# A change to a kernel

A Trainium2 kernel in raw Bass. Each change is traced through the code before it is run; then its result is given, and at the end why.

## The inputs

From the reference program:

~~~python
kernel_name = 'mk_seq_postln_d1_jaxref_r8_549e9b'
_drawn_inputs = setup_inputs
def setup_inputs(seed: int=0):
    np.random.seed(seed)
    _w = jnp.asarray
    def _L0_attn_setup():
        import jax, jax.numpy as jnp
        import numpy as np
        HEAD_NUM = 16
        NEG_BIG = 1000000.0
        key = jax.random.key(seed)
        ks = jax.random.split(key, 5)
        E = 128
        B, S = (1, 512)
        x = jax.random.normal(ks[0], (B, S, E), dtype=jnp.float32)
        W1 = jax.random.normal(ks[1], (E, 3 * E), dtype=jnp.float32) * (1.0 / np.sqrt(E))
        b1 = jax.random.normal(ks[2], (3 * E,), dtype=jnp.float32) * 0.02
        Wp = jax.random.normal(ks[3], (E, E), dtype=jnp.float32) * (1.0 / np.sqrt(E))
        bp = jax.random.normal(ks[4], (E,), dtype=jnp.float32) * 0.02
        return {'x': x, 'W1': W1, 'b1': b1, 'Wp': Wp, 'bp': bp}
    _L0_attn_in = _L0_attn_setup()
    def _L0_ffn_setup():
        import jax, jax.numpy as jnp
        import numpy as np
        DIM = 128
        def _reference_tuple_inner(x, W_r, W_k, W_v, mu_r, mu_k):
            B, T, C = x.shape
            x_prev = jnp.concatenate([jnp.zeros((B, 1, C), x.dtype), x[:, :-1, :]], axis=1)
            xr = mu_r * x + (1.0 - mu_r) * x_prev
            xk = mu_k * x + (1.0 - mu_k) * x_prev
            r = jax.nn.sigmoid(jnp.einsum('btc,dc->btd', xr, W_r))
            k = jnp.einsum('btc,dc->btd', xk, W_k)
            k_act = jnp.square(jax.nn.relu(k))
            out = r * jnp.einsum('btc,dc->btd', k_act, W_v)
            new_state = x[:, -1, :]
            return (out, new_state)
        key = jax.random.key(seed)
        ks = jax.random.split(key, 6)
        B, T, C = (8, 256, DIM)
        x = jax.random.normal(ks[0], (B, T, C), dtype=jnp.float32)
        s = 1.0 / np.sqrt(C)
        W_r = jax.random.uniform(ks[1], (C, C), jnp.float32, -s, s)
        W_k = jax.random.uniform(ks[2], (C, C), jnp.float32, -s, s)
        W_v = jax.random.uniform(ks[3], (C, C), jnp.float32, -s, s)
        mu_r = jax.random.uniform(ks[4], (C,), jnp.float32)
        mu_k = jax.random.uniform(ks[5], (C,), jnp.float32)
        return {'x': x, 'W_r': W_r, 'W_k': W_k, 'W_v': W_v, 'mu_r': mu_r, 'mu_k': mu_k}
    _L0_ffn_in = _L0_ffn_setup()
    _d = {'L0_attn_x': _L0_attn_in['x'], 'L0_attn_W1': _L0_attn_in['W1'], 'L0_attn_b1': _L0_attn_in['b1'], 'L0_attn_Wp': _L0_attn_in['Wp'], 'L0_attn_bp': _L0_attn_in['bp'], 'L0_ffn_W_r': _L0_ffn_in['W_r'], 'L0_ffn_W_k': _L0_ffn_in['W_k'], 'L0_ffn_W_v': _L0_ffn_in['W_v'], 'L0_ffn_mu_r': _L0_ffn_in['mu_r'], 'L0_ffn_mu_k': _L0_ffn_in['mu_k']}
    _x0 = _d['L0_attn_x']
    _d['L0_attn_x'] = jax.random.normal(jax.random.fold_in(jax.random.key(seed), 1), (16, 512, 128), dtype=_x0.dtype)
    del _x0
    return _d
def setup_inputs(seed=0):
    import zlib
    import numpy as np
    out = dict(_drawn_inputs(seed))
    spreads = {}
    factors = {'L0_attn_b1': 3.065, 'L0_attn_bp': 2.784, 'L0_ffn_W_r': 3.182, 'L0_ffn_mu_r': 6.298}
    for name, (base, spread) in spreads.items():
        noise = np.random.default_rng([zlib.crc32(name.encode()), seed]).standard_normal(out[name].shape)
        drawn = base * np.exp(spread * noise) if base else spread * noise
        out[name] = jnp.asarray(drawn.astype(out[name].dtype))
    for name, factor in factors.items():
        out[name] = (out[name] * factor).astype(out[name].dtype)
    return out
~~~

## The kernel

This version passes the check below. Parts that the changes do not touch are left out, as marked.

~~~python
from contextlib import ExitStack
import concourse.bass as bass
from concourse import mybir
F32 = mybir.dt.float32
BF16 = mybir.dt.bfloat16
ACT = mybir.ActivationFunctionType
ALU = mybir.AluOpType
AX_X = mybir.AxisListType.X
P = 128
BATCH, SEQ, E = 16, 512, 128
HEADS, DH = 16, 8
PAIRS = HEADS // 2
BLK = 128
HROWS = 64
QBLK = 64
NQBLK = SEQ // QBLK
TT = SEQ // P
CHUNKS = 5
GROUPS = 2 * CHUNKS
BANKS = 3
QUARTET = 4
TERMS = 6 * DH
MROWS = 2
PARTS = 3
SLOTS = 6
COPIES = ((0, PARTS), (PARTS, 2), (PARTS + 2, 1))
MAXIMA = QUARTET * NQBLK
LOADED = 16 * 2 * 2
EPS = 1e-5
MASKED = -1e30
SCALE = DH ** -0.5
C_IDENT, C_DUP, C_MASK, C_END = 0, 128, 256, 320
OFFSET = {"X": 3, "A": 2, "S": 1, "T": 0, "D": -1, "E": -2, "F": -3}
FIRST_STEP, LAST_STEP = -3, 17
SPARE_USES = {
    ("X", "xT"): (6, 1),
    ("A", "q"): (0, 1), ("A", "k"): (1, 1),
    ("S", "v"): (9, 0), ("S", "max0"): (6, 0),
    ("T", "max1"): (1, 0), ("T", "sums0"): (8, 1),
    ("D", "sums1"): (2, 0), ("D", "attnT"): (3, 0), ("D", "project"): (4, 0), ("D", "hT"): (8, 0),
    ("E", "key"): (2, 1), ("E", "gate"): (5, 0), ("E", "value"): (7, 0),
}
LATE = ("T", "D", "E", "F")
EARLY_OPS = (("k", 0), ("xT", 1))
LEAD = 0
def bank(n):
    return n % BANKS
def bank_free(n):
    return n - BANKS + 1
def active(stage, b):
    return 0 <= b + OFFSET[stage] < BATCH
def before(stage, b):
    return min(max(b + OFFSET[stage], 0), BATCH)
def late(b, g):
    t = GROUPS * b + g + LEAD
    return t // GROUPS, t % GROUPS
FINISHED = {("project", BATCH - 1), ("hT", BATCH - 1), ("key", BATCH - 1), ("gate", BATCH - 1), ("value", BATCH - 1),
            ("gate", BATCH - 2), ("value", BATCH - 2)}
MOVED = {("sums1", BATCH - 1): (1, 1), ("attnT", BATCH - 1): (2, 1), ("key", BATCH - 2): (2, 0)}
# ... lines 60 to 62 left out
    return 1 if (use, n) in EARLY_OPS else 0
def spare_order():
    order = {}
    for b in range(FIRST_STEP, LAST_STEP + 1):
        for g in range(GROUPS):
            for place in range(2):
                due = [(stage, use, frame) for (stage, use), at in SPARE_USES.items()
                       for frame, fg in [late(b, g) if stage in LATE else (b, g)]
                       if MOVED.get((use, before(stage, frame)), at) == (fg, place) and active(stage, frame)]
                assert len(due) <= 1, due
                order[b, g, place] = [(stage, use, before(stage, frame)) for stage, use, frame in due
                                      if (use, before(stage, frame)) not in FINISHED]
    return order
ORDER = spare_order()
def shifted(b, g, by):
    at = GROUPS * b + g + by
    return at // GROUPS, at % GROUPS, 0
def spare_counts():
    counts, used = {}, {}
    for uses in ORDER.values():
        for _, use, n in uses:
            k = spare_bank(use, n)
            counts[use, n] = used.get(k, 0)
            used[k] = counts[use, n] + 1
    return counts
COUNTS = spare_counts()
# ... lines 89 to 95 left out
def max_chunk(c):
    wide = SEQ - QBLK * c
    if c in (0, CHUNKS - 1):
        return [(NQBLK - 1 - c, 0, wide)]
    return [(NQBLK - 1 - c, 0, wide), (c - 1, wide, SEQ - wide)]
def half_of(i, hh):
    return hh ^ (i % 2)
def block_program(nc, x, W1, b1, Wp, bp, Wr, Wk, Wv, mu_r, mu_k, consts, out):
    with ExitStack() as ctx:
        def sb(name, shape, dt=F32):
            return ctx.enter_context(nc.sbuf_tensor(name, shape, dt))
        def ps(name, shape):
            return ctx.enter_context(nc.psum_tensor(name, shape, F32))
        def sem(name):
            return ctx.enter_context(nc.semaphore(name))
        cst = sb("cst", [P, C_END])
        ident = cst[:, C_IDENT:C_IDENT + P]
        dup = sb("dup", [P, P], BF16)
        qmask = sb("qmask", [P, 2, QBLK], BF16)
        w1 = sb("w1", [E, 3 * E])
        w1p = sb("w1p", [E, 3, E])
        wff = sb("wff", [E, 3, E])
        wffT = sb("wffT", [E, 3, E])
        wp = sb("wp", [E, E])
        bp_row = sb("bp_row", [1, E])
        ones = sb("ones", [1, P])
        one_rows = sb("one_rows", [MROWS, SEQ], BF16)
        bias = sb("bias", [P, 2 * E])
        vcol = sb("vcol", [E, 1])
        mus = sb("mus", [P, 2])
        half_power = sb("half_power", [P, TT])
        xa = sb("xa", [P, TT, E])
        xT = sb("xT", [P, BANKS, SEQ])
        qk_rest = sb("qk_rest", [P, 2, SEQ])
        qk_parts = sb("qk_parts", [P, 2 * (SLOTS - 1), SEQ], BF16)
# ... lines 131 to 140 left out
        attnT = sb("attnT", [E, SEQ])
# ... lines 142 to 149 left out
        hT = sb("hT", [P, SEQ + 1])
# ... lines 151 to 154 left out
        ksq = sb("ksq", [P, SEQ])
        gate = sb("gate", [P, SEQ])
# ... lines 157 to 166 left out
        tps = ps("tps", [P, BANKS, SEQ])
        sps = ps("sps", [P, BANKS, SEQ])
        ops = ps("ops", [P, SEQ])
        spare = ps("spare", [P, SEQ])
        d_parts = nc.dram_tensor("d_parts", (2, 2, 2, PAIRS, DH, SLOTS, SEQ), BF16, kind="Internal").ap()
        d_max = nc.dram_tensor("d_max", (2, MROWS, 2, MAXIMA, QBLK), BF16, kind="Internal").ap()
        w1_in = sem("w1_in")
        consts_in = sem("consts_in")
        biases_in = sem("biases_in")
        weights_in = sem("weights_in")
# ... lines 177 to 179 left out
        setup_pe = sem("setup_pe")
        setup_act = sem("setup_act")
        setup_dve = sem("setup_dve")
        armed = sem("armed")
        xa_in = sem("xa_in")
        xres_in = sem("xres_in")
        spare_written = [sem("spare_written"), sem("ops_written"), sem("sps_written")]
        spare_read = [sem("spare_read"), sem("ops_read"), sem("sps_read")]
# ... lines 188 to 222 left out
        finish = {name: sem("finish_" + name) for name in (
            "project", "y", "stats", "moments", "rstd", "h", "hT", "hT_copied", "step", "mix_k", "mix_r", "key", "relu",
            "ksq", "gate", "gate_copied", "value", "gated", "z", "stats2", "moments2", "rstd2", "result")}
        gate_written = sem("gate_written")
        gate_copied = sem("gate_copied")
        value_written = sem("value_written")
        gated_done = sem("gated_done")
        def wait(eng, semaphore, value):
            if value > 0:
                eng.wait_ge(semaphore, value)
        def is_written(eng, use, n, taken=None):
            if 0 <= n < BATCH and spare_bank(use, n) != taken:
                eng.wait_ge(spare_written[spare_bank(use, n)], COUNTS[use, n] + 1)
        def is_read(eng, use, n, taken=None):
            if 0 <= n < BATCH and spare_bank(use, n) != taken:
                eng.wait_ge(spare_read[spare_bank(use, n)], COUNTS[use, n] + 1)
        def part(i, t):
            return qk_parts[:, t if i == 0 else 2 * PARTS - 1 - t, :]
        spares = [spare, ops, sps[:, 0]]
        def run_steps(step):
            for b in range(FIRST_STEP, LAST_STEP + 1):
                step(b)
        block = ctx.enter_context(nc.Block())
        LAST = BATCH - 1
        HALF = SEQ // 2
        first_banks = [spare, sps[:, 1]]
        gate_banks = [tps[:, 0], tps[:, 1]]
        value_banks = [tps[:, 2], sps[:, 2]]
        def tiles_of(half):
            return range(2 * half, 2 * half + 2)
        def load_operand(queue, par, half, qk_i, hh):
            prs = slice(QUARTET * half, QUARTET * half + QUARTET)
            r = HROWS * hh
            queue.dma_start((qop, kop)[qk_i][r:r + TERMS, par, prs, :],
                            d_parts[par, qk_i, hh, prs].rearrange("p d s n -> (d s) p n")).then_inc(ops_in[half], 16)
        def parts_apart(w):
            apart = SLOTS - w
            return qk_parts[:, 0:2 * apart].rearrange("r (k t) n -> r k t n", k=2)[:, :, 0:w]
        @block.sync
        def _(sp):
            sp.dma_start(xa[:], x[0].rearrange("(t p) e -> p t e", p=P)).then_inc(xa_in, 16)
            sp.dma_start(cst[:], consts).then_inc(consts_in, 16)
            sp.dma_start(w1[:], W1).then_inc(w1_in, 16)
            for dst, src in (
                (wp[:], Wp),
                (wff[:, 0, :], Wr), (wff[:, 1, :], Wk), (wff[:, 2, :], Wv),
                (bp_row[:], bp.rearrange("(o n) -> o n", o=1)),
                (mus[:, 0:1], mu_r.rearrange("(n o) -> n o", o=1)),
                (mus[:, 1:2], mu_k.rearrange("(n o) -> n o", o=1)),
            ):
                sp.dma_start(dst, src).then_inc(weights_in, 16)
            def load_max(par, half, count):
                wait(sp, max_split, count + 1)
                sp.dma_start(d_max[half].rearrange("i h r q -> r i h q"),
                             negmax_parts[:].rearrange("r i (h q) -> r i h q", h=2)).then_inc(max_out, 16)
                wait(sp, max_out, 16 * (count + 1))
                for hh in range(2):
                    r = HROWS * hh + TERMS
                    for odd in range(2):
                        sp.dma_start(qop[r:r + MROWS, par, QUARTET * half + odd:QUARTET * half + QUARTET:2, :],
                                     d_max[half, :, half_of(odd, hh)].rearrange(
                                         "i (p o a) q -> o i p (a q)", o=2, a=NQBLK)[odd])\
                            .then_inc(max_in[half], 16)
            def step(b):
# ... lines 287 to 296 left out
                        load_operand(sp, other, 1, 1, hh)
                if active("T", b):
                    load_max(par, 1, 2 * before("T", b) + 1)
                if active("X", b) and before("X", b) > 0:
                    is_written(sp, "xT", before("X", b) - 1)
                    sp.dma_start(xa[:], x[b + OFFSET["X"]].rearrange("(t p) e -> p t e", p=P)).then_inc(xa_in, 16)
                if active("A", b) and before("A", b) == 0:
                    for i in range(2):
                        sp.wait_ge(qk_split, i + 1)
# ... lines 306 to 340 left out
        @block.tensor
        def _(pe):
            def setup_rest():
                pe.wait_ge(weights_in, 16 * 7)
                for i in range(3):
                    last = nc.tensor.transpose(tps[:, 0, E * i:E * i + E], wff[:, i, :], ident)
                last.then_inc(setup_pe, 1)
                pe.wait_ge(biases_in, 16 * 5)
                nc.tensor.matmul(tps[:, 1, 0:E], ones[:], bp_row[:], start=True, stop=False)
                nc.tensor.matmul(tps[:, 1, 0:E], bias[:, 2:3].to_broadcast([E, P]), wp[:], start=False, stop=True)\
                    .then_inc(setup_pe, 1)
            def rowmax_transpose(spare, par, half):
                src = rowmax[:, par, QUARTET * half:QUARTET * half + QUARTET, :].rearrange("p a b -> p (a b)")
                return nc.tensor.transpose(spare[0:MAXIMA, 0:P], src, ident)
            def tokens_by_weights(spare, tokensT, weights):
                for t in range(TT):
                    last = nc.tensor.matmul(spare[:, P * t:P * t + P], tokensT[:, P * t:P * t + P], weights,
                                            start=True, stop=True)
                return last
            def spare_use(use, n):
                k, par = spare_bank(use, n), n % 2
                spare = spares[k]
                wait(pe, spare_read[k], COUNTS[use, n])
                if k == 2:
                    pe.wait_ge(s_reduced, 4 * GROUPS * BATCH)
                if use == "xT":
                    wait(pe, xa_in, 16 * (n + 1))
                    if n == 0:
                        pe.wait_ge(consts_in, 16)
                    for t in range(TT):
                        last = nc.tensor.transpose(spare[:, P * t:P * t + P], xa[:, t, :], ident)
                elif use in ("q", "k"):
                    is_read(pe, "xT", n, k)
                    if n == 0:
                        pe.wait_ge(setup_dve, "qk".index(use) + 1)
                    last = nc.tensor.matmul(spare[:], w1p[:, "qk".index(use), :], xT[:, n % BANKS], start=True, stop=True)
                elif use == "v":
                    is_read(pe, "xT", n, k)
                    if n == 0:
                        pe.wait_ge(setup_dve, 3)
                    last = tokens_by_weights(spare, xT[:, n % BANKS], w1p[:, 2, :])
                elif use == "max0":
                    wait(pe, s_reduced, 4 * GROUPS * n + 2 * GROUPS)
                    last = rowmax_transpose(spare, par, 0)
                elif use == "max1":
                    wait(pe, s_reduced, 4 * GROUPS * (n + 1))
                    last = rowmax_transpose(spare, par, 1)
                elif use in ("sums0", "sums1"):
                    half = int(use[-1])
                    wait(pe, o_copied, 2 * n + half + 1)
                    for t in range(TT):
                        last = nc.tensor.transpose(spare[:, P * t:P * t + P], osum[:, half, P * t:P * t + P], ident)
                elif use == "attnT":
                    is_read(pe, "sums0", n, k)
                    is_read(pe, "sums1", n, k)
                    for t in range(TT):
                        last = nc.tensor.transpose(spare[:, P * t:P * t + P],
                                                   attn[:, t].rearrange("q h d -> q (h d)"), ident)
                elif use == "project":
                    is_read(pe, "attnT", n, k)
                    last = tokens_by_weights(spare, attnT, wp[:])
                elif use == "hT":
                    wait(pe, h_done, n + 1)
                    for t in range(TT):
                        last = nc.tensor.transpose(spare[:, P * t:P * t + P], h[:, par, t, :], ident)
                elif use == "key":
                    wait(pe, mixed_done, 2 * n + 1)
                    last = nc.tensor.matmul(spare[:], wffT[:, 1, :], mixed[:, 1, :], start=True, stop=True)
                elif use == "gate":
                    wait(pe, mixed_done, 2 * n + 2)
                    last = tokens_by_weights(spare, mixed[:, 0, :], wffT[:, 0, :])
                elif use == "value":
                    wait(pe, ksq_done, n + 1)
                    last = tokens_by_weights(spare, ksq, wffT[:, 2, :])
                last.then_inc(spare_written[k], 1)
            def t_chunks(batch, g, i):
                n, par = 4 * GROUPS * batch + 4 * g + i, batch % 2
                half, c = divmod(g, CHUNKS)
                if n == 0:
                    pe.wait_ge(setup_act, 2)
                    pe.wait_ge(kop_ones, 16 * 2)
                if c == 0 and i == 0:
                    wait(pe, max_in[half], 64 * (batch + 1))
                wait(pe, exp_done, bank_free(n + 1))
                chunks = [exp_chunk(c, i), exp_chunk(c, i + 1)]
                for j in range(len(chunks[0])):
                    for k in range(2):
                        t, hh, a, off, w = chunks[k][j]
                        pair = QUARTET * half + t
                        r = slice(HROWS * hh, HROWS * hh + TERMS + MROWS)
                        last = nc.tensor.matmul(tps[:, bank(n + k), off:off + w],
                                                kop[r, par, pair, BLK * a:BLK * a + BLK],
                                                qop[r, par, pair, BLK * a:SEQ], start=True, stop=True)
                        if j == len(chunks[0]) - 1:
                            last.then_inc(t_done, 1)
            def s_masks(batch, g, i):
                n = 4 * GROUPS * batch + 4 * g + i
                half, c = divmod(g, CHUNKS)
                wait(pe, s_reduced, bank_free(n + 1))
                if n == 0:
                    pe.wait_ge(setup_dve, 4)
                blocks = max_chunk(c)
                for k in range(2):
                    r = slice(HROWS * k, HROWS * k + QBLK)
# ... lines 445 to 511 left out
            def by_weights(bank, half, tokensT, weights):
                for i, t in enumerate(tiles_of(half)):
                    last = nc.tensor.matmul(bank[:, P * i:P * i + P], tokensT[:, P * t:P * t + P], weights,
                                            start=True, stop=True)
                return last
            is_read(pe, "attnT", LAST)
            for half in range(2):
                by_weights(first_banks[half], half, attnT, wp[:]).then_inc(finish["project"], 1)
            wait(pe, mixed_done, 2 * LAST)
            tokens_by_weights(sps[:, 2], mixed[:, 0, :], wffT[:, 0, :]).then_inc(gate_written, 1)
            wait(pe, ksq_done, LAST)
            tokens_by_weights(sps[:, 0], ksq, wffT[:, 2, :]).then_inc(value_written, 1)
            for half in range(2):
                pe.wait_ge(finish["h"], half + 1)
                for i, t in enumerate(tiles_of(half)):
                    last = nc.tensor.transpose(first_banks[half][:, P * i:P * i + P], h[:, LAST % 2, t, :], ident)
                last.then_inc(finish["hT"], 1)
            def finish_key(half):
                pe.wait_ge(finish["mix_k"], half + 1)
                nc.tensor.matmul(first_banks[half][:, 0:HALF], wffT[:, 1, :],
                                 mixed[:, 1, HALF * half:HALF * half + HALF], start=True, stop=True)\
                    .then_inc(finish["key"], 1)
            def finish_gate(half):
                pe.wait_ge(finish["mix_r"], half + 1)
                by_weights(gate_banks[half], half, mixed[:, 0, :], wffT[:, 0, :]).then_inc(finish["gate"], 1)
            def finish_value(half):
                pe.wait_ge(finish["ksq"], half + 1)
                if half == 1:
                    pe.wait_ge(gate_copied, 1)
                by_weights(value_banks[half], half, ksq, wffT[:, 2, :]).then_inc(finish["value"], 1)
            finish_key(0)
            finish_gate(0)
            finish_key(1)
            finish_value(0)
            finish_gate(1)
            finish_value(1)
        @block.scalar
        def _(act):
            for i in range(2):
                for hh in range(2):
                    act.dma_start(bias[HROWS * hh:HROWS * hh + HROWS, i:i + 1],
                                  b1.rearrange("(p h i d o) -> h i p d o", h=2, i=3, d=DH, o=1)[hh, i])\
                        .then_inc(biases_in, 16)
            act.dma_start(bias[:, 2:3], b1.rearrange("(a i d o) -> i a d o", i=3, d=DH, o=1)[2]).then_inc(biases_in, 16)
            act.wait_ge(ones_ready, 1)
            for hh in range(2):
                r = HROWS * hh + TERMS
                act.dma_start(kop[r:r + MROWS].rearrange("r a p n -> r (a p) n"),
                              one_rows[:].unsqueeze(1).to_broadcast([MROWS, 2 * PAIRS, SEQ])).then_inc(kop_ones, 16)
            act.wait_ge(biases_in, 16 * 5)
            def setup_rest():
                act.wait_ge(setup_pe, 1)
                nc.scalar.copy(wffT[:, 0:2].rearrange("p a b -> p (a b)"), tps[:, 0, 0:2 * E])
                nc.scalar.activation(wffT[:, 2, :], tps[:, 0, 2 * E:3 * E], ACT.Copy, scale=0.5).then_inc(setup_act, 1)
                act.wait_ge(setup_pe, 2)
                nc.scalar.copy(bias[:, E:2 * E], tps[:, 1, 0:E]).then_inc(setup_act, 1)
            def spare_use(use, n):
                if use in ("sums0", "sums1", "project", "value"):
                    return
                k, par = spare_bank(use, n), n % 2
                spare = spares[k]
                if use in ("max0", "max1"):
                    wait(act, max_split, 2 * n + int(use[-1]))
                is_written(act, use, n)
                if use == "xT":
                    ins = nc.scalar.copy(xT[:, n % BANKS], spare[:])
                elif use == "v":
                    if n == 0:
                        act.wait_ge(vop_cleared, 2)
                    wait(act, pv_done, GROUPS * (n - 1))
                    places = vop[:, par].rearrange("k t p h (c d) -> k (t p) (h c) d", d=DH)
                    ins = nc.scalar.copy(places[:, :, 0:6:5, :],
                                         spare[:].rearrange("k (a h d) -> k a h d", h=2, d=DH))
                elif use == "attnT":
                    ins = nc.scalar.copy(attnT[:], spare[:])
                elif use in ("q", "k"):
                    i = "qk".index(use)
                    if n == 1:
                        act.wait_ge(first_out[1], 48)
                    wait(act, parts_out, 48 * (n - 1))
                    nc.scalar.activation(part(i, 0), spare[:], ACT.Identity, bias=bias[:, i:i + 1])\
                        .then_inc(qk_high, 1)
                    return
                elif use in ("max0", "max1"):
                    ins = nc.scalar.activation(negmax[:], spare[0:MAXIMA, 0:P], ACT.Copy, scale=-1.0)
                elif use == "hT":
                    wait(act, mixed_done, 2 * n)
                    ins = nc.scalar.copy(hT[:, 1:SEQ + 1], spare[:])
                elif use == "key":
                    wait(act, ksq_done, n)
                    ins = nc.scalar.activation(krelu[:], spare[:], ACT.Relu)
                elif use == "gate":
                    is_read(act, "value", n - 1, k)
                    ins = nc.scalar.activation(gate[:], spare[:], ACT.Tanh, scale=0.5)
                ins.then_inc(spare_read[k], 1)
# ... lines 607 to 618 left out
            def split_middle(n, i):
                is_read(act, "qk"[i], n)
                nc.scalar.copy(part(i, 1), qk_rest[:, i, :]).then_inc(qk_middle, 1)
# ... lines 622 to 660 left out
        def _(dve):
            nc.vector.memset(one_rows[:], 1.0).then_inc(ones_ready, 1)
            nc.vector.memset(ones[:], 1.0)
            nc.vector.memset(hT[:, 0:1], 0.0)
            nc.vector.memset(half_power[:], -0.5).then_inc(armed, 1)
            dve.wait_ge(w1_in, 16)
            for i in range(3):
                order = "c (h p d) -> c h p d" if i < 2 else "c (p h d) -> c h p d"
                nc.vector.tensor_copy(
                    w1p[:, i, :].rearrange(order, h=2, d=DH),
                    w1[:].rearrange("c (p h i d) -> c i h p d", h=2, i=3, d=DH)[:, i]).then_inc(setup_dve, 1)
            dve.wait_ge(consts_in, 16)
            nc.vector.tensor_copy(dup[:], cst[:, C_DUP:C_DUP + P])
            for j in range(2):
                last = nc.vector.tensor_copy(qmask[:, j, :], cst[:, C_MASK:C_MASK + QBLK])
            last.then_inc(setup_dve, 1)
            dve.wait_ge(biases_in, 16 * 5)
            def reduce_chunk(batch, g, i):
                n, par = 4 * GROUPS * batch + 4 * g + i, batch % 2
                half, c = divmod(g, CHUNKS)
                wait(dve, s_done, n + 1)
                for a, off, w in max_chunk(c):
                    last = nc.vector.reduce_max(rowmax[:, par, QUARTET * half + i, a:a + 1],
                                                sps[:, bank(n), off:off + w], axis=AX_X)
                last.then_inc(s_reduced, 1)
# ... lines 686 to 693 left out
            def spare_use(use, n):
                if use not in ("q", "k", "sums0", "sums1", "project", "value"):
                    return
                k = spare_bank(use, n)
                spare = spares[k]
                if use in ("q", "k"):
                    i = "qk".index(use)
                    wait(dve, qk_high, 2 * n + i + 1)
                    wait(dve, qk_split, 2 * (n - 1) + i + 1)
                    last = nc.vector.scalar_tensor_tensor(qk_rest[:, i, :], spare[:], bias[:, i:i + 1], part(i, 0),
                                                          ALU.add, ALU.subtract)
                elif use in ("sums0", "sums1"):
                    half = int(use[-1])
                    is_written(dve, use, n)
                    is_written(dve, "attnT", n - 1, k)
                    tiles = spare[:].rearrange("q (t r s h d) -> q s t r h d", t=TT, r=QUARTET, s=2, h=2)
                    nc.vector.reciprocal(inv[:, half], tiles[:, 1, :, :, :, 0]).then_inc(inv_done, 1)
                    wait(dve, inv_done, 2 * n + half + 1)
                    for t in range(TT):
                        last = nc.vector.tensor_tensor(
                            attn[:, t, DH * half:DH * half + DH].rearrange("q (r h) d -> q r h d", h=2),
                            tiles[:, 0, t], inv[:, half, t].unsqueeze(3).to_broadcast([P, QUARTET, 2, DH]), ALU.mult)
                elif use == "project":
                    wait(dve, xbias_done, n + 1)
                    is_written(dve, use, n)
                    last = nc.vector.tensor_tensor(y[:].rearrange("p t e -> p (t e)"), spare[:],
                                                   xbias[:].rearrange("p t e -> p (t e)"), ALU.add)
                elif use == "value":
                    wait(dve, z_done, n)
                    is_read(dve, "gate", n, k)
                    is_written(dve, use, n)
                    last = nc.vector.scalar_tensor_tensor(gated[:], gate[:], 1.0, spare[:], ALU.add, ALU.mult)
                last.then_inc(spare_read[k], 1)
# ... lines 727 to 831 left out
        def _(pool):
# ... lines 833 to 839 left out
            def mask_group(batch, g):
                wait(pool, exp_done, 4 * GROUPS * batch + 4 * g + 4)
                for _, _, _, off, _ in exp_chunk(g % CHUNKS, 0):
                    v = probs[:, g % 2, :, off:off + BLK]
                    last = nc.gpsimd.affine_select(out=v, in_=v, compare_op=ALU.is_ge, fill=0.0, base=0,
                                                   pattern=[[0, QUARTET], [1, BLK]], channel_multiplier=-1)
                last.then_inc(masked, 1)
            def split_low(n, i):
                wait(pool, qk_middle, 2 * n + i + 1)
                nc.gpsimd.tensor_tensor(part(i, 2), qk_rest[:, i, :], part(i, 1), ALU.subtract).then_inc(qk_split, 1)
            def split_max(n, half):
                m = 2 * n + half
                is_read(pool, ("max0", "max1")[half], n)
                wait(pool, max_out, 16 * m)
                nc.gpsimd.tensor_scalar(negmax_parts[:, 0, :], negmax[:], 1.0, 0.0, ALU.mult, ALU.add).then_inc(max_high, 1)
                wait(pool, max_high, m + 1)
                nc.gpsimd.tensor_tensor(negmax_parts[:, 1, :], negmax[:], negmax_parts[:, 0, :], ALU.subtract)\
                    .then_inc(max_split, 1)
            def inverse_deviation(i, n, done_moments, done_eps, done_rstd):
                wait(pool, done_moments, n + 1)
                nc.gpsimd.tensor_scalar(vareps[:, i, :], moments[:, i, :, 1], EPS, None, ALU.add).then_inc(done_eps, 1)
                wait(pool, done_eps, n + 1)
                nc.gpsimd.tensor_tensor(rstd[:, i, :], vareps[:, i, :], half_power[:], ALU.pow).then_inc(done_rstd, 1)
            def mix_step(n):
                is_read(pool, "hT", n)
                nc.gpsimd.tensor_tensor(step_d[:], hT[:, 1:SEQ + 1], hT[:, 0:SEQ], ALU.subtract)\
                    .then_inc(step_done, 1)
            def mix_sum(n, i):
                wait(pool, step_done if i == 1 else mixed_done, n + 1 if i == 1 else 2 * n + 1)
                nc.gpsimd.tensor_scalar(scaled[:], step_d[:], mus[:, i:i + 1], None, ALU.mult).then_inc(scaled_done, 1)
                wait(pool, scaled_done, 2 * n + 2 - i)
                nc.gpsimd.tensor_tensor(mixed[:, i, :], scaled[:], hT[:, 0:SEQ], ALU.add).then_inc(mixed_done, 1)
            def step(b):
                for g in range(GROUPS):
# ... lines 874 to 876 left out
                    if tg == 1 and active("F", tb) and before("F", tb) < LAST - 1:
                        inverse_deviation(1, before("F", tb), moments2_done, vareps2_done, rstd2_done)
                    for half, use in enumerate(("max0", "max1")):
                        for _, due, n in ORDER.get(shifted(b, g, -1), []):
                            if due == use:
                                split_max(n, half)
                    if g in (2, 3) and active("A", b):
                        split_low(before("A", b), g - 2)
                    if tg == 2 and active("D", tb):
                        n = before("D", tb)
                        if n == 0:
                            pool.wait_ge(setup_act, 2)
                        wait(pool, xres_in, 16 * (n + 1))
                        is_read(pool, "project", n - 1)
                        nc.gpsimd.tensor_tensor(xbias[:], xres[:],
                                                bias[:, E:2 * E].unsqueeze(1).to_broadcast([P, TT, E]),
                                                ALU.add).then_inc(xbias_done, 1)
                    if tg == 4 and active("E", tb) and before("E", tb) < LAST:
                        n = before("E", tb)
                        is_read(pool, "key", n)
                        nc.gpsimd.tensor_tensor(ksq[:], krelu[:], krelu[:], ALU.mult).then_inc(ksq_done, 1)
                    if tg == 5 and active("D", tb) and before("D", tb) < LAST:
                        inverse_deviation(0, before("D", tb), moments_done, vareps_done, rstd_done)
# ... lines 900 to 902 left out
                        wait(pool, result_done, n)
                        nc.gpsimd.tensor_tensor(z[:].rearrange("p t e -> p (t e)"), gated[:],
                                                h[:, n % 2].rearrange("p t e -> p (t e)"), ALU.add).then_inc(z_done, 1)
                    if tg == 9 and active("D", tb) and before("D", tb) < LAST:
                        mix_step(before("D", tb))
                        mix_sum(before("D", tb), 1)
                    if active("T", tb):
                        mask_group(before("T", tb), tg)
# ... lines 911 to 927 left out
def shape_constants(np):
    c = np.zeros((P, C_END), np.float32)
    c[:, C_IDENT:C_IDENT + P] = np.eye(P)
    c[:, C_DUP:C_DUP + P] = np.tile(np.eye(QBLK), (2, 2))
    c[:, C_MASK:C_MASK + QBLK] = np.tile(np.triu(np.full((QBLK, QBLK), MASKED), 1), (2, 1))
    return c
INPUTS = ["L0_attn_x", "L0_attn_W1", "L0_attn_b1", "L0_attn_Wp", "L0_attn_bp",
          "L0_ffn_W_r", "L0_ffn_W_k", "L0_ffn_W_v", "L0_ffn_mu_r", "L0_ffn_mu_k"]
def kernel(**inputs):
    import numpy as np
    import concourse.bacc as bacc
    from concourse.bass_utils import run_bass_kernel_spmd
    nc = bacc.Bacc("TRN2", target_bir_lowering=False, num_devices=1)
    arrays = {name: np.ascontiguousarray(inputs[name]) for name in INPUTS}
    arrays["shape_constants"] = shape_constants(np)
    args = [nc.dram_tensor(name, a.shape, mybir.dt.from_np(a.dtype), kind="ExternalInput").ap()
            for name, a in arrays.items()]
    args.append(nc.dram_tensor("out", (BATCH, SEQ, E), F32, kind="ExternalOutput").ap())
    block_program(nc, *args)
    return run_bass_kernel_spmd(nc, [arrays], core_ids=[0]).results[0]["out"]
~~~

## The check

Each version is built for the chip and then run in the instruction-level simulator with its race detector on. The run must end, and the outputs must be finite and agree with the reference within bounds. A version can fail by a data race, a semaphore race, a deadlock, NaN or inf, wrong values, a read of memory that it has not written, or a refusal by the build. The simulator fills memory that was never written with NaN and refuses most reads of bytes that still belong to an earlier tile.

## Change 1, to the kernel above

~~~diff
--- before.py
+++ after.py
@@ -25,23 +25,23 @@
 SLOTS = 6
 COPIES = ((0, PARTS), (PARTS, 2), (PARTS + 2, 1))
 MAXIMA = QUARTET * NQBLK
+COLUMNS = 5
 LOADED = 16 * 2 * 2
 EPS = 1e-5
 MASKED = -1e30
 SCALE = DH ** -0.5
 C_IDENT, C_DUP, C_MASK, C_END = 0, 128, 256, 320
 OFFSET = {"X": 3, "A": 2, "S": 1, "T": 0, "D": -1, "E": -2, "F": -3}
-FIRST_STEP, LAST_STEP = -3, 17
+FIRST_STEP, LAST_STEP = -2, 17
 SPARE_USES = {
-    ("X", "xT"): (6, 1),
     ("A", "q"): (0, 1), ("A", "k"): (1, 1),
-    ("S", "v"): (9, 0), ("S", "max0"): (6, 0),
+    ("S", "v"): (9, 1), ("S", "max0"): (5, 1),
     ("T", "max1"): (1, 0), ("T", "sums0"): (8, 1),
-    ("D", "sums1"): (2, 0), ("D", "attnT"): (3, 0), ("D", "project"): (4, 0), ("D", "hT"): (8, 0),
-    ("E", "key"): (2, 1), ("E", "gate"): (5, 0), ("E", "value"): (7, 0),
+    ("D", "sums1"): (2, 0), ("D", "attnT"): (3, 0), ("D", "project"): (4, 0), ("D", "hT"): (7, 1),
+    ("E", "key"): (3, 1), ("E", "gate"): (5, 0), ("E", "value"): (6, 1),
 }
 LATE = ("T", "D", "E", "F")
-EARLY_OPS = (("k", 0), ("xT", 1))
+EARLY_OPS = (("k", 0),)
 LEAD = 0
 def bank(n):
     return n % BANKS
@@ -100,7 +100,7 @@
     return [(NQBLK - 1 - c, 0, wide), (c - 1, wide, SEQ - wide)]
 def half_of(i, hh):
     return hh ^ (i % 2)
-def block_program(nc, x, W1, b1, Wp, bp, Wr, Wk, Wv, mu_r, mu_k, consts, out):
+def block_program(nc, x, xT_in, W1, columns, Wp, bp, Wff, consts, out):
     with ExitStack() as ctx:
         def sb(name, shape, dt=F32):
             return ctx.enter_context(nc.sbuf_tensor(name, shape, dt))
@@ -112,19 +112,17 @@
         ident = cst[:, C_IDENT:C_IDENT + P]
         dup = sb("dup", [P, P], BF16)
         qmask = sb("qmask", [P, 2, QBLK], BF16)
-        w1 = sb("w1", [E, 3 * E])
         w1p = sb("w1p", [E, 3, E])
-        wff = sb("wff", [E, 3, E])
         wffT = sb("wffT", [E, 3, E])
+        value_weights = sb("value_weights", [E, E])
         wp = sb("wp", [E, E])
         bp_row = sb("bp_row", [1, E])
         ones = sb("ones", [1, P])
         one_rows = sb("one_rows", [MROWS, SEQ], BF16)
-        bias = sb("bias", [P, 2 * E])
-        vcol = sb("vcol", [E, 1])
-        mus = sb("mus", [P, 2])
+        scalars = sb("scalars", [P, COLUMNS])
+        mus = scalars[:, 3:5]
+        bias_row = sb("bias_row", [P, E])
         half_power = sb("half_power", [P, TT])
-        xa = sb("xa", [P, TT, E])
         xT = sb("xT", [P, BANKS, SEQ])
         qk_rest = sb("qk_rest", [P, 2, SEQ])
         qk_parts = sb("qk_parts", [P, 2 * (SLOTS - 1), SEQ], BF16)
@@ -181,7 +179,7 @@
         setup_act = sem("setup_act")
         setup_dve = sem("setup_dve")
         armed = sem("armed")
-        xa_in = sem("xa_in")
+        xT_loaded = [sem("xT_loaded0"), sem("xT_loaded1"), sem("xT_loaded2")]
         xres_in = sem("xres_in")
         spare_written = [sem("spare_written"), sem("ops_written"), sem("sps_written")]
         spare_read = [sem("spare_read"), sem("ops_read"), sem("sps_read")]
@@ -260,17 +258,11 @@
             return qk_parts[:, 0:2 * apart].rearrange("r (k t) n -> r k t n", k=2)[:, :, 0:w]
         @block.sync
         def _(sp):
-            sp.dma_start(xa[:], x[0].rearrange("(t p) e -> p t e", p=P)).then_inc(xa_in, 16)
+            sp.dma_start(xT[:, 0], xT_in[0]).then_inc(xT_loaded[0], 16)
             sp.dma_start(cst[:], consts).then_inc(consts_in, 16)
-            sp.dma_start(w1[:], W1).then_inc(w1_in, 16)
-            for dst, src in (
-                (wp[:], Wp),
-                (wff[:, 0, :], Wr), (wff[:, 1, :], Wk), (wff[:, 2, :], Wv),
-                (bp_row[:], bp.rearrange("(o n) -> o n", o=1)),
-                (mus[:, 0:1], mu_r.rearrange("(n o) -> n o", o=1)),
-                (mus[:, 1:2], mu_k.rearrange("(n o) -> n o", o=1)),
-            ):
-                sp.dma_start(dst, src).then_inc(weights_in, 16)
+            sp.dma_start(wp[:], Wp).then_inc(weights_in, 16)
+            sp.dma_start(bp_row[:], bp.rearrange("(o n) -> o n", o=1)).then_inc(weights_in, 16)
+            sp.dma_start(wffT[:], Wff).then_inc(weights_in, 16)
             def load_max(par, half, count):
                 wait(sp, max_split, count + 1)
                 sp.dma_start(d_max[half].rearrange("i h r q -> r i h q"),
@@ -297,9 +289,10 @@
                         load_operand(sp, other, 1, 1, hh)
                 if active("T", b):
                     load_max(par, 1, 2 * before("T", b) + 1)
-                if active("X", b) and before("X", b) > 0:
-                    is_written(sp, "xT", before("X", b) - 1)
-                    sp.dma_start(xa[:], x[b + OFFSET["X"]].rearrange("(t p) e -> p t e", p=P)).then_inc(xa_in, 16)
+                if active("X", b):
+                    n = before("X", b)
+                    is_written(sp, "v", n - BANKS)
+                    sp.dma_start(xT[:, n % BANKS], xT_in[b + OFFSET["X"]]).then_inc(xT_loaded[n % BANKS], 16)
                 if active("A", b) and before("A", b) == 0:
                     for i in range(2):
                         sp.wait_ge(qk_split, i + 1)
@@ -341,13 +334,9 @@
         @block.tensor
         def _(pe):
             def setup_rest():
-                pe.wait_ge(weights_in, 16 * 7)
-                for i in range(3):
-                    last = nc.tensor.transpose(tps[:, 0, E * i:E * i + E], wff[:, i, :], ident)
-                last.then_inc(setup_pe, 1)
-                pe.wait_ge(biases_in, 16 * 5)
+                pe.wait_ge(weights_in, 16 * 3)
                 nc.tensor.matmul(tps[:, 1, 0:E], ones[:], bp_row[:], start=True, stop=False)
-                nc.tensor.matmul(tps[:, 1, 0:E], bias[:, 2:3].to_broadcast([E, P]), wp[:], start=False, stop=True)\
+                nc.tensor.matmul(tps[:, 1, 0:E], scalars[:, 2:3].to_broadcast([E, P]), wp[:], start=False, stop=True)\
                     .then_inc(setup_pe, 1)
             def rowmax_transpose(spare, par, half):
                 src = rowmax[:, par, QUARTET * half:QUARTET * half + QUARTET, :].rearrange("p a b -> p (a b)")
@@ -363,21 +352,12 @@
                 wait(pe, spare_read[k], COUNTS[use, n])
                 if k == 2:
                     pe.wait_ge(s_reduced, 4 * GROUPS * BATCH)
-                if use == "xT":
-                    wait(pe, xa_in, 16 * (n + 1))
+                if use in ("q", "k"):
+                    wait(pe, xT_loaded[n % BANKS], 16 * (n // BANKS + 1))
                     if n == 0:
-                        pe.wait_ge(consts_in, 16)
-                    for t in range(TT):
-                        last = nc.tensor.transpose(spare[:, P * t:P * t + P], xa[:, t, :], ident)
-                elif use in ("q", "k"):
-                    is_read(pe, "xT", n, k)
-                    if n == 0:
-                        pe.wait_ge(setup_dve, "qk".index(use) + 1)
+                        pe.wait_ge(w1_in, 16)
                     last = nc.tensor.matmul(spare[:], w1p[:, "qk".index(use), :], xT[:, n % BANKS], start=True, stop=True)
                 elif use == "v":
-                    is_read(pe, "xT", n, k)
-                    if n == 0:
-                        pe.wait_ge(setup_dve, 3)
                     last = tokens_by_weights(spare, xT[:, n % BANKS], w1p[:, 2, :])
                 elif use == "max0":
                     wait(pe, s_reduced, 4 * GROUPS * n + 2 * GROUPS)
@@ -387,6 +367,8 @@
                     last = rowmax_transpose(spare, par, 1)
                 elif use in ("sums0", "sums1"):
                     half = int(use[-1])
+                    if n == half == 0:
+                        pe.wait_ge(consts_in, 16)
                     wait(pe, o_copied, 2 * n + half + 1)
                     for t in range(TT):
                         last = nc.tensor.transpose(spare[:, P * t:P * t + P], osum[:, half, P * t:P * t + P], ident)
@@ -411,7 +393,7 @@
                     last = tokens_by_weights(spare, mixed[:, 0, :], wffT[:, 0, :])
                 elif use == "value":
                     wait(pe, ksq_done, n + 1)
-                    last = tokens_by_weights(spare, ksq, wffT[:, 2, :])
+                    last = tokens_by_weights(spare, ksq, value_weights[:])
                 last.then_inc(spare_written[k], 1)
             def t_chunks(batch, g, i):
                 n, par = 4 * GROUPS * batch + 4 * g + i, batch % 2
@@ -438,7 +420,7 @@
                 half, c = divmod(g, CHUNKS)
                 wait(pe, s_reduced, bank_free(n + 1))
                 if n == 0:
-                    pe.wait_ge(setup_dve, 4)
+                    pe.wait_ge(setup_dve, 1)
                 blocks = max_chunk(c)
                 for k in range(2):
                     r = slice(HROWS * k, HROWS * k + QBLK)
@@ -520,7 +502,7 @@
             wait(pe, mixed_done, 2 * LAST)
             tokens_by_weights(sps[:, 2], mixed[:, 0, :], wffT[:, 0, :]).then_inc(gate_written, 1)
             wait(pe, ksq_done, LAST)
-            tokens_by_weights(sps[:, 0], ksq, wffT[:, 2, :]).then_inc(value_written, 1)
+            tokens_by_weights(sps[:, 0], ksq, value_weights[:]).then_inc(value_written, 1)
             for half in range(2):
                 pe.wait_ge(finish["h"], half + 1)
                 for i, t in enumerate(tiles_of(half)):
@@ -538,7 +520,7 @@
                 pe.wait_ge(finish["ksq"], half + 1)
                 if half == 1:
                     pe.wait_ge(gate_copied, 1)
-                by_weights(value_banks[half], half, ksq, wffT[:, 2, :]).then_inc(finish["value"], 1)
+                by_weights(value_banks[half], half, ksq, value_weights[:]).then_inc(finish["value"], 1)
             finish_key(0)
             finish_gate(0)
             finish_key(1)
@@ -547,24 +529,19 @@
             finish_value(1)
         @block.scalar
         def _(act):
-            for i in range(2):
-                for hh in range(2):
-                    act.dma_start(bias[HROWS * hh:HROWS * hh + HROWS, i:i + 1],
-                                  b1.rearrange("(p h i d o) -> h i p d o", h=2, i=3, d=DH, o=1)[hh, i])\
-                        .then_inc(biases_in, 16)
-            act.dma_start(bias[:, 2:3], b1.rearrange("(a i d o) -> i a d o", i=3, d=DH, o=1)[2]).then_inc(biases_in, 16)
+            act.dma_start(w1p[:], W1).then_inc(w1_in, 16)
+            act.dma_start(scalars[:], columns).then_inc(biases_in, 16)
             act.wait_ge(ones_ready, 1)
             for hh in range(2):
                 r = HROWS * hh + TERMS
                 act.dma_start(kop[r:r + MROWS].rearrange("r a p n -> r (a p) n"),
                               one_rows[:].unsqueeze(1).to_broadcast([MROWS, 2 * PAIRS, SEQ])).then_inc(kop_ones, 16)
-            act.wait_ge(biases_in, 16 * 5)
+            act.wait_ge(biases_in, 16)
             def setup_rest():
+                act.wait_ge(weights_in, 16 * 3)
+                nc.scalar.activation(value_weights[:], wffT[:, 2, :], ACT.Copy, scale=0.5).then_inc(setup_act, 1)
                 act.wait_ge(setup_pe, 1)
-                nc.scalar.copy(wffT[:, 0:2].rearrange("p a b -> p (a b)"), tps[:, 0, 0:2 * E])
-                nc.scalar.activation(wffT[:, 2, :], tps[:, 0, 2 * E:3 * E], ACT.Copy, scale=0.5).then_inc(setup_act, 1)
-                act.wait_ge(setup_pe, 2)
-                nc.scalar.copy(bias[:, E:2 * E], tps[:, 1, 0:E]).then_inc(setup_act, 1)
+                nc.scalar.copy(bias_row[:], tps[:, 1, 0:E]).then_inc(setup_act, 1)
             def spare_use(use, n):
                 if use in ("sums0", "sums1", "project", "value"):
                     return
@@ -573,9 +550,7 @@
                 if use in ("max0", "max1"):
                     wait(act, max_split, 2 * n + int(use[-1]))
                 is_written(act, use, n)
-                if use == "xT":
-                    ins = nc.scalar.copy(xT[:, n % BANKS], spare[:])
-                elif use == "v":
+                if use == "v":
                     if n == 0:
                         act.wait_ge(vop_cleared, 2)
                     wait(act, pv_done, GROUPS * (n - 1))
@@ -589,7 +564,7 @@
                     if n == 1:
                         act.wait_ge(first_out[1], 48)
                     wait(act, parts_out, 48 * (n - 1))
-                    nc.scalar.activation(part(i, 0), spare[:], ACT.Identity, bias=bias[:, i:i + 1])\
+                    nc.scalar.activation(part(i, 0), spare[:], ACT.Identity, bias=scalars[:, i:i + 1])\
                         .then_inc(qk_high, 1)
                     return
                 elif use in ("max0", "max1"):
@@ -663,18 +638,12 @@
             nc.vector.memset(ones[:], 1.0)
             nc.vector.memset(hT[:, 0:1], 0.0)
             nc.vector.memset(half_power[:], -0.5).then_inc(armed, 1)
-            dve.wait_ge(w1_in, 16)
-            for i in range(3):
-                order = "c (h p d) -> c h p d" if i < 2 else "c (p h d) -> c h p d"
-                nc.vector.tensor_copy(
-                    w1p[:, i, :].rearrange(order, h=2, d=DH),
-                    w1[:].rearrange("c (p h i d) -> c i h p d", h=2, i=3, d=DH)[:, i]).then_inc(setup_dve, 1)
             dve.wait_ge(consts_in, 16)
             nc.vector.tensor_copy(dup[:], cst[:, C_DUP:C_DUP + P])
             for j in range(2):
                 last = nc.vector.tensor_copy(qmask[:, j, :], cst[:, C_MASK:C_MASK + QBLK])
             last.then_inc(setup_dve, 1)
-            dve.wait_ge(biases_in, 16 * 5)
+            dve.wait_ge(biases_in, 16)
             def reduce_chunk(batch, g, i):
                 n, par = 4 * GROUPS * batch + 4 * g + i, batch % 2
                 half, c = divmod(g, CHUNKS)
@@ -700,7 +669,7 @@
                     i = "qk".index(use)
                     wait(dve, qk_high, 2 * n + i + 1)
                     wait(dve, qk_split, 2 * (n - 1) + i + 1)
-                    last = nc.vector.scalar_tensor_tensor(qk_rest[:, i, :], spare[:], bias[:, i:i + 1], part(i, 0),
+                    last = nc.vector.scalar_tensor_tensor(qk_rest[:, i, :], spare[:], scalars[:, i:i + 1], part(i, 0),
                                                           ALU.add, ALU.subtract)
                 elif use in ("sums0", "sums1"):
                     half = int(use[-1])
@@ -889,7 +858,7 @@
                         wait(pool, xres_in, 16 * (n + 1))
                         is_read(pool, "project", n - 1)
                         nc.gpsimd.tensor_tensor(xbias[:], xres[:],
-                                                bias[:, E:2 * E].unsqueeze(1).to_broadcast([P, TT, E]),
+                                                bias_row[:].unsqueeze(1).to_broadcast([P, TT, E]),
                                                 ALU.add).then_inc(xbias_done, 1)
                     if tg == 4 and active("E", tb) and before("E", tb) < LAST:
                         n = before("E", tb)
@@ -903,8 +872,9 @@
                         wait(pool, result_done, n)
                         nc.gpsimd.tensor_tensor(z[:].rearrange("p t e -> p (t e)"), gated[:],
                                                 h[:, n % 2].rearrange("p t e -> p (t e)"), ALU.add).then_inc(z_done, 1)
+                    if tg == 8 and active("D", tb) and before("D", tb) < LAST:
+                        mix_step(before("D", tb))
                     if tg == 9 and active("D", tb) and before("D", tb) < LAST:
-                        mix_step(before("D", tb))
                         mix_sum(before("D", tb), 1)
                     if active("T", tb):
                         mask_group(before("T", tb), tg)
@@ -933,13 +903,29 @@
     return c
 INPUTS = ["L0_attn_x", "L0_attn_W1", "L0_attn_b1", "L0_attn_Wp", "L0_attn_bp",
           "L0_ffn_W_r", "L0_ffn_W_k", "L0_ffn_W_v", "L0_ffn_mu_r", "L0_ffn_mu_k"]
+def by_use(np, a):
+    parts = a.reshape(a.shape[:-1] + (PAIRS, 2, 3, DH))
+    return [np.swapaxes(parts[..., 0, :], -3, -2).reshape(a.shape[:-1] + (E,)),
+            np.swapaxes(parts[..., 1, :], -3, -2).reshape(a.shape[:-1] + (E,)),
+            parts[..., 2, :].reshape(a.shape[:-1] + (E,))]
+def laid_out(np, x, W1, b1, Wp, bp, Wr, Wk, Wv, mu_r, mu_k):
+    return {
+        "x": x,
+        "x_by_channel": np.swapaxes(x, 1, 2),
+        "W1": np.stack(by_use(np, W1), axis=1),
+        "columns": np.stack(by_use(np, b1) + [mu_r, mu_k], axis=1),
+        "Wp": Wp,
+        "bp": bp,
+        "Wff": np.stack([Wr.T, Wk.T, Wv.T], axis=1),
+        "shape_constants": shape_constants(np),
+    }
 def kernel(**inputs):
     import numpy as np
     import concourse.bacc as bacc
     from concourse.bass_utils import run_bass_kernel_spmd
     nc = bacc.Bacc("TRN2", target_bir_lowering=False, num_devices=1)
-    arrays = {name: np.ascontiguousarray(inputs[name]) for name in INPUTS}
-    arrays["shape_constants"] = shape_constants(np)
+    arrays = {name: np.ascontiguousarray(a) for name, a in
+              laid_out(np, *[np.asarray(inputs[name]) for name in INPUTS]).items()}
     args = [nc.dram_tensor(name, a.shape, mybir.dt.from_np(a.dtype), kind="ExternalInput").ap()
             for name, a in arrays.items()]
     args.append(nc.dram_tensor("out", (BATCH, SEQ, E), F32, kind="ExternalOutput").ap())
~~~

### Trace

1. Hunks in order.
 - Constants: COLUMNS added; FIRST_STEP -3 to -2; `xT` leaves SPARE_USES; v goes to (9,1), max0 to (5,1), hT to (7,1), key to (3,1), value to (6,1); EARLY_OPS loses ("xT",1).
 - Signature and buffers: w1, wff, bias, vcol, mus and xa give way to value_weights, scalars [P,5], `mus = scalars[:, 3:5]` and bias_row.
 - Semaphores: xa_in becomes three xT_loaded.
 - sync: xT DMA'd directly; weights_in now totals 48.
 - tensor: setup_rest loses the transposes and the biases_in wait; q/k wait on xT_loaded and w1_in; sums0 gains consts_in; value reads value_weights; s_masks waits setup_dve 1.
 - scalar: W1 and columns DMAs; value_weights and bias_row written.
 - vector: w1p copies and their setup_dve increments removed.
 - gpsimd: bias_row; mix_step at tg 8.
 - Host: layouts by numpy.

2. Host layouts. W1 columns were viewed "(p h i d)", p=8, h=2, i=3, d=8. `by_use` reshapes to (8,2,3,8) and swaps p and h for i=0,1, giving (h p d); i=2 stays (p h d). Stacking on axis 1 gives [128,3,128], matching w1p. The columns array is q, k, v, mu_r, mu_k: [128,5]. Old bias rows 64*hh+(p d) are the same (h p d) order. `Wff` stacks transposes as [128,3,128], as the PE transposes did. Argument order matches the new signature. These agree.

3. xT loading. Does every batch arrive once? Batch 0 comes from the preamble. With OFFSET X=3, step -2 loads n=1, step -1 loads n=2, step 0 loads n=3 into slot 0, step 12 loads n=15. For n=3, `is_written(sp, "v", 0)` holds the overwrite until v(0) is written; v(0) is due at step -1. q(0) and k(0) precede it on PE, whose matmuls complete in program order by the Trainium skill's PSUM page. For n=1 and 2 the index is negative and no wait is emitted. PE waits 16*(n//3+1) on slot n%3: 16 for n=0,1,2, 32 for n=3, 96 for n=15. The next increment of a slot follows v(n-3), which follows PE's wait on that slot. This closes.

4. Removed waits in PE setup_rest. The matmul reads `scalars[:, 2:3]` and `ones` with only `weights_in` awaited. Is scalars ordered? DVE waits biases_in before any q/k subtraction, and that subtraction increments spare_read. A later bank-0 use, q(1) at (-1,0,1), waits spare_read[0] >= 1, which would carry the order. Where setup_rest is called is left out, so this stays a possible race, unresolved.

5. ACT setup. value_weights is written after weights_in 48, and setup_act reaches 2 in total. PE's t_chunks waits setup_act 2 at n=0, long before value(0). bias_row is awaited by Pool with setup_act 2. Both close. scalars for ACT and DVE: each waits biases_in 16, and one DMA supplies exactly 16. Pool's mus reads come after the same chain.

6. Moved spare uses: collisions. The places are (0,1), (1,1), (9,1), (5,1), (1,0), (8,1), (2,0), (3,0), (4,0), (7,1), (3,1), (5,0), (6,1), all distinct. At step 16, MOVED puts sums1 of batch 15 at (1,1), where k is inactive (16+2=18), and key of batch 14 at (2,0), vacated by sums1. The assertion holds.

7. Moved max0: is its data ready at (5,1)? PE waits `4 * GROUPS * n + 2 * GROUPS`, 20 for n=0: four tiles in each of g=0..4. All precede g=5, so the transpose itself can proceed.

8. Moved max0: who consumes it? ACT writes `negmax`; Pool's split_max turns it into negmax_parts and increments max_split. Pool finds the use through
 `for _, due, n in ORDER.get(shifted(b, g, -1), []):`
 and `shifted` ends with `return at // GROUPS, at % GROUPS, 0`. The key always has place 0. Does place 0 still list max0? Before the change max0 sat at (6,0), so at g=7 Pool looked up (b,6,0) and found it. Now `("S", "max0"): (5, 1)` sits under (b,5,1). At g=6 Pool looks up (b,5,0), which holds only gate, when gate is active. No g yields a key with place 1. MOVED has no max0 entry and the diff leaves shifted unchanged. So the printed loop never issues split_max(n, 0).

9. Could another line issue it? Lines 833 to 839, 874 to 876, 900 to 902 and 911 to 927 of Pool are left out, but they are unchanged, and the passing code already issued max0 through this loop. A second call would have double-counted max_split against the `2 * n + int(use[-1])` waits, so the printed counts leave no room for it.

10. Following the miss. max1 remains at (1,0), so split_max(0,1) is due at step 0, g=2. It first does `is_read(pool, "max1", 0)`. ACT's max1(0) does `wait(act, max_split, 1)` before reading. max_split is still 0: its first increment should come from split_max(0,0). There Pool would wait for ACT and ACT for max_split. On SP, the half-0 load_max with count 0 would wait `max_split >= 1` too, although its call line is left out. PE's first t_chunks waits `max_in[half]` >= 64, and those DMAs come from load_max only. No engine can raise max_split, on any schedule.

11. Remaining moves. hT at (7,1) precedes mix_step at tg 8, with `is_read(pool, "hT", n)` guarding it. For value at (6,1), ksq is issued at tg 4 and awaited by ksq_done. key at (3,1) precedes Pool's tg 4 use. v at (9,1) is still in step n-1, before batch n's T work. Nothing further surfaces. dup and ident are reached through consts_in at sums0, and qmask through setup_dve 1.

12. Weighing. The missing biases_in wait is only a possible race and depends on an unseen call position. The lost split_max for max0 is certain: ACT, Pool and PE stall around step 0 with max_split at 0. The forecast is a deadlock.

Verdict before the run: it deadlocks (chance of passing: 4 in 100).

### Result

The version failed with a data race.

~~~text
RaceCondition: Single-core race (core 0)
READ(ones) without proper synchronization with prior op WRITE(ones) which is DVE instruction #2, but this READ is only synchronized with DVE instructions through #0.
Prior Instruction I-9318 : DVE Memset out=[dt.float32@ones_set:[[128, 1], [1, 128]]] mode=Const constant=1065353216 
Current Instruction I-698 :  PE Matmult wait:S[weights_in]>=48 out=[dt.float32@tps_set+512:[[1536, 128], [1, 128]]] in=[dt.float32@bp_row_set:[[128, 1], [1, 128]], dt.float32@ones_set:[[128, 1], [1, 128]]] start_tensor_calc=True stop_tensor_calc=False tile_size=(32, 128) tile_position=(0, 0) 
  Fil
~~~

## Trying a fix

The message says that PE instruction I-698, the matmul in `setup_rest`, reads `ones` after only `weights_in` >= 48, while DVE instruction #2, I-9318, writes it; PE is ordered with DVE through #0 only. The end of the message is cut. The first `q` use used to wait on `setup_dve`, incremented after that memset; the change replaced this by `w1_in`. `ones_ready` would be too early, since memset #1 raises it. `setup_dve` >= 1 follows all the memsets, and its one remaining printed increment is already counted in `s_masks`. The same change dropped PE's `biases_in` wait, so the next matmul reads `scalars` unordered (trace step 4). Separately, steps 8 and 9 hold: Pool looks up only place 0, so `max0` at (5, 1) never gets its `split_max`. This repair supplies both waits and both places.

~~~diff
--- before.py
+++ after.py
@@ -336,4 +336,6 @@
             def setup_rest():
                 pe.wait_ge(weights_in, 16 * 3)
+                pe.wait_ge(setup_dve, 1)
+                pe.wait_ge(biases_in, 16)
                 nc.tensor.matmul(tps[:, 1, 0:E], ones[:], bp_row[:], start=True, stop=False)
                 nc.tensor.matmul(tps[:, 1, 0:E], scalars[:, 2:3].to_broadcast([E, P]), wp[:], start=False, stop=True)\
@@ -847,7 +849,8 @@
                         inverse_deviation(1, before("F", tb), moments2_done, vareps2_done, rstd2_done)
                     for half, use in enumerate(("max0", "max1")):
-                        for _, due, n in ORDER.get(shifted(b, g, -1), []):
-                            if due == use:
-                                split_max(n, half)
+                        for place in range(2):
+                            for _, due, n in ORDER.get(shifted(b, g, -1)[:2] + (place,), []):
+                                if due == use:
+                                    split_max(n, half)
                     if g in (2, 3) and active("A", b):
                         split_low(before("A", b), g - 2)
~~~

The two waits order `ones` and `scalars` before their matmuls. Their producers need only DMAs that no wait of PE holds back, so no cycle arises. With both places, Pool finds `max0` at g=6 and still finds `max1` once at g=2, so `max_split` follows its counts. The remaining risk is a left-out line that relied on the removed waits or on the old places of `max0`, `v`, `hT`, `key` or `value`; a pass is more likely than not. Chance of passing: 77 in 100.

The patched version passed the check.

The run confirms that the two waits and the wider lookup pass together; it tests none of the three alone, and the patched version was not run on a chip. The patch cures the `ones` read. It orders `scalars` too and lets Pool find `max0`, with no part of the change given up. `setup_dve` also follows `consts_in` and the `dup` and `qmask` copies, so it waits for more than the memset; `armed`, raised by the `half_power` memset, also follows `ones`.

## Why change 1 failed

The rule that decides the case is that a read on one engine of what another engine writes has to be ordered after the write, by a wait directly or through a chain of waits; it comes from the message and from the Trainium skill's architecture page, which calls unsynchronized access a real hazard. Before the change the q/k branch's `pe.wait_ge(setup_dve, "qk".index(use) + 1)` likely protected the read.

The increment behind the new wait sits on the last `qmask` copy, behind the memset on a queue that the Trainium skill's PSUM page calls strict FIFO.

The rule for the lookup is that a consumer which finds its work by key has to look up every place where that work may stand.

On a chip the outcome of the `ones` read alone is unclear: the memset starts without a wait while PE waits for DMAs, so it may usually finish first (not run).

The trace in hindsight. Step 4 went wrong. It wrote "The matmul reads `scalars[:, 2:3]` and `ones` with only `weights_in` awaited", then asked only about `scalars`. `ones` went unfollowed, although its memset has no increment and the deleted q/k waits on `setup_dve` were printed; step 3 passed over that deletion without listing what it had covered.

Step 11 also erred in writing that dup and ident "are reached through consts_in at sums0". `dup` is written by a vector `tensor_copy`, which PE's wait on `consts_in` does not cover, and max0(0) reads `ident` at step -1, before sums0(0) at step 0. In the failing version what orders both is the `setup_dve` wait in `s_masks`, since the vector engine waits `consts_in` before that increment. For `dup` this is likely only, since the lines that read it are left out.

Step 12 then ranked the set-up matmul's reads below a stall near step 0. Set-up reads are likely met earlier, and a race detector needs no unlucky schedule.

Steps 8 and 9 hold in the code: place 1 is never looked up, so `split_max` for max0 is lost. The failing run stopped before that could show, and no run had the waits without the Pool hunk, so the deadlock was not seen.

To carry over. When a change deletes set-up work together with the semaphore waits on it, list every buffer that those waits also covered, here likely `ones`, whose memset carries no increment, and find another wait for each remaining reader.
